# A change to a kernel

A Trainium2 kernel in raw Bass. Each change is traced through the code before it is run; then its result is given, and at the end why.

## The inputs

From the reference program:

~~~python
kernel_name = 'mk_macaron_d1_jaxref_r4_6a38c8'
~~~

The reference program's inputs, by name, type and shape:

~~~text
L0_attn_resid: float32 [2, 1024, 1024]
L0_attn_Wq: float32 [1024, 1024]
L0_attn_Wk: float32 [1024, 256]
L0_attn_Wv: float32 [1024, 256]
L0_attn_Wo: float32 [1024, 1024]
L0_ffn_gate_w: float32 [8, 1024]
L0_ffn_base_w: float32 [1024, 1024]
L0_ffn_base_b: float32 [1024]
L0_ffn_lora_A: float32 [8, 16, 1024]
L0_ffn_lora_B: float32 [8, 1024, 16]
~~~

## The kernel

This version passes the check below. Parts that the changes do not touch are left out, as marked.

~~~python
from contextlib import ExitStack
import numpy as np
import concourse.bass as bass
from concourse import mybir
F32 = mybir.dt.float32
F32R = mybir.dt.float32r
BF16 = mybir.dt.bfloat16
U32 = mybir.dt.uint32
ALU = mybir.AluOpType
ACT = mybir.ActivationFunctionType
P = 128
B, T, D = 2, 1024, 1024
N = B * T
KC = D // P
NT = N // P
HALF = 512
NH, NKV, DH = 32, 8, 32
G = NH // NKV
NG = B * NKV
E, R = 8, 16
ER = E * R
WIDE = D + ER + E
# ... lines 23 to 25 left out
def split_products(pe, out, stat_hi, stat_lo, mov_hi, mov_lo, start, stop):
    pe.matmul(out, stat_hi, mov_hi, start=start, stop=False)
    pe.matmul(out, stat_hi, mov_lo, start=False, stop=False)
    return pe.matmul(out, stat_lo, mov_hi, start=False, stop=stop)
# ... lines 30 to 32 left out
def ffn_weights(nc, ctx, name):
    def pair(n, shape):
        return [ctx.enter_context(nc.sbuf_tensor(f"{name}_{n}_{part}", shape, F32R)) for part in ("hi", "lo")]
# ... lines 36 to 39 left out
def ffn_stage(nc, name, x_src, x_dst, base_b, consts, ident, chunk_loaded, prep=None, attn=None):
# ... lines 41 to 43 left out
    with ExitStack() as ctx:
        def sb(n, shape, dt):
            return ctx.enter_context(nc.sbuf_tensor(f"{name}_{n}", shape, dt))
        def sem(n):
            return ctx.enter_context(nc.semaphore(f"{name}_{n}"))
        fw = ffn_weights(nc, ctx, name)
        (wt_hi, wt_lo), (bt_hi, bt_lo) = fw["wt"], fw["bt"]
        if prep:
            early = prep["early"]
# ... lines 53 to 58 left out
            wq_hi, wq_lo = prep["wq"]
# ... lines 60 to 65 left out
        hT_hi = sb("hT_hi", [P, 2, KC, P], F32R)
        hT_lo = sb("hT_lo", [P, 2, KC, P], F32R)
# ... lines 68 to 87 left out
        expert = sb("expert", [P, E], F32)
        ps = attn["ps"] if attn else ctx.enter_context(nc.psum_tensor(f"{name}_ps", [P, 8, HALF], F32))
        hT_ps = ps[:, 0:2, :].rearrange("p a (c n) -> p (a c) n", n=P)
        PARTS = [slice(0, 400), slice(400, 800), slice(800, D)]
# ... lines 92 to 114 left out
        x_loaded = [sem(f"x_loaded{s}") for s in range(4)]
# ... lines 116 to 123 left out
        if attn:
            ctx_loaded = [sem(f"ctx_loaded{s}") for s in range(2)]
            wo_done = sem("wo_done")
            wo_added = sem("wo_added")
        passed = sem("passed")
        const_loaded = sem("const_loaded")
        if prep:
            ident_loaded = sem("ident_loaded")
        CONSTS = 16
# ... lines 133 to 135 left out
        w_lo_done = sem("w_lo_done")
        ln_step = sem("ln_step")
        std_ready = sem("std_ready")
        h_ready = sem("h_ready")
        h_turned = sem("h_turned")
        hT_hi_done = sem("hT_hi_done")
        hT_lo_done = sem("hT_lo_done")
        gl_done = sem("gl_done")
        route = sem("route")
        exp_done = sem("exp_done")
# ... lines 146 to 155 left out
        def x_wait(eng, i, u):
            eng.wait_ge(x_loaded[u % 4], (i + u // 4) * 16 + 16)
        def first_tile(t):
            return isinstance(t, int) and t == 0
        def load_x(eng, t, s):
            eng.dma_start(x_ring[:, s, :], x_src[bass.ds(t * P, P), :]).then_inc(x_loaded[s], 16)
        def load_bias(eng):
            eng.dma_start(half_bias[:], base_b.rearrange("(a n) -> a n", a=1).broadcast_to([P, D])).then_inc(bias_loaded, 16)
        def load_ctx(eng, t, par):
            for part, src in enumerate((attn["ctx_hi"], attn["ctx_lo"])):
                eng.dma_start(ctxT[par][:, part, :, :].bitcast(F32), src[bass.ds(t, 1), :, :, :].rearrange("t c p n -> p (t c) n")).then_inc(ctx_loaded[par], 16)
        def run_tiles(eng, step):
            for u in range(2 if prep else 0, 4):
                step(0, u, u, 3)
            with eng.Fori(1, NT // 4 - 1, 1) as i:
                for u in range(4):
                    step(i, 4 * i + u, u, 3)
            for u in range(4):
                step(NT // 4 - 1, NT - 4 + u, u, 3 - u)
        def early_tile(t):
            return t - (NT - 4) if prep and isinstance(t, int) and t >= NT - 4 else None
        def wq_piece(part, i, u):
            return flat((wq_hi, wq_lo)[part])[:, bass.ds((4 * i + u) * PIECE, PIECE)]
        block = ctx.enter_context(nc.Block())
        @block.sync
        def _(sp):
            if prep:
                sp.dma_start(ident[:], consts["identity"]).then_inc(ident_loaded, 16)
            load_x(sp, 0, 0)
# ... lines 185 to 191 stand in the diff
                        load_x(sp, 1, 1)
                    if c in RAW_FREE:
                        sp.wait_ge(w_lo_done, RAW_FREE[c])
                    if c == KC - 1:
                        load_x(sp, 2, 2)
                    if c < KC:
                        sp.dma_start(raw_view(c), prep["ffn_w"][c, :, :]).then_inc(chunk_loaded[c], 16)
                    else:
                        sp.dma_start(raw_view(c)[:, 0:D], prep["ffn_bt"]).then_inc(chunk_loaded[c], 16)
                    if c == 3:
                        sp.dma_start(expert[:], consts["expert"]).then_inc(const_loaded, 16)
                load_bias(sp)
            if attn:
                for c in range(KC):
                    if c == 5:
                        load_x(sp, 2, 2)
# ... lines 208 to 213 stand in the diff
                if attn and more >= 2 and not first_tile(t):
                    sp.wait_ge(wo_done, 2 * t + 2)
                    load_ctx(sp, t + 2, u % 2)
                if more >= 3:
                    s = (u + 3) % 4
                    sp.wait_ge(stored[s], (i + (u + 3) // 4) * 16 + (16 if s == 3 else 0))
                    load_x(sp, t + 3, s)
                if early_tile(t) is not None:
                    sp.wait_ge(stored[u], 16 + (16 if u == 3 else 0))
                    sp.dma_start(early[:, u, :], x_dst[u * P:(u + 1) * P, :]).then_inc(early_loaded, 16)
                if prep:
                    sp.wait_ge(wq_lo_done, 4 * i + (u + 1))
                    sp.dma_start(wq_raw[:, u % 2, :], prep["Wq"][bass.ds((2 * i + u // 2) * P, P), (u % 2) * PIECE:(u % 2 + 1) * PIECE]).then_inc(wq_loaded[u % 2], 16)
                    half = slice((u % 2) * P // 2, (u % 2 + 1) * P // 2)
                    sp.dma_start(prep["copy"]["wt"][bass.ds(2 * i + u // 2, 1), half, :].rearrange("c p n -> (c p) n"),
                                 prep["ffn_w"][bass.ds(2 * i + u // 2, 1), half, :].rearrange("c p n -> (c p) n")).then_inc(copy_stored, 16)
                sp.wait_ge(ffn_added, 3 * t + 6)
                sp.dma_start(x_dst[bass.ds(t * P, P), :], x_ring[:, u, :]).then_inc(stored[u], 16)
            if prep:
                for u in range(2):
                    step(0, u, u, 3)
            run_tiles(sp, step)
            for s in range(4):
                sp.wait_ge(stored[s], 16 * (NT // 4) + (16 if s == 3 else 0))
            if prep:
                sp.wait_ge(copy_stored, 16 * (1 + NT))
        @block.gpsimd
# ... lines 241 to 246 stand in the diff
            with pool.Fori(0, NT // 4, 1) as i:
                for u in range(4):
                    pool.wait_ge(h_ready, 4 * i + u + 1)
                    pool.tensor_tensor(x_ring[:, u, :], x_ring[:, u, :], half_bias[:], ALU.add).then_inc(bias_added, 1)
                    if prep:
                        pool.wait_ge(wq_hi_done, 4 * i + (u + 1))
                        pool.tensor_tensor(wq_piece(1, i, u), wq_raw[:, u % 2, :], wq_piece(0, i, u).bitcast(F32),
                                           ALU.subtract).then_inc(wq_lo_done, 1)
        @block.tensor
        def _(pe):
            pe.sem_inc(ffn_added, 3)
# ... lines 258 to 271 stand in the diff
            def turn_h(t):
                pe.wait_ge(h_ready, t + 1)
                pe.wait_ge(hT_lo_done, t)
                if not isinstance(t, int) or t > 0:
                    pe.wait_ge(lowT_lo_done, t)
                    pe.wait_ge(ffn_added, 3 * t)
                for c in range(KC):
                    last = pe.transpose(hT_ps[:, c, :], h[:, c * P:(c + 1) * P], ident[:])
                last.then_inc(h_turned, 1)
            def base(t, par, part, landing=False):
                cols = slice(PARTS[part].start, WIDE if part == 2 else PARTS[part].stop)
                out = ps[:, 2 + part + (par if part == 2 else 0), 0:cols.stop - cols.start]
                if part < 2:
                    pe.wait_ge(ffn_added, 3 * t + part + 1)
                else:
                    pe.wait_ge(hT_lo_done, t + 1)
                    if not isinstance(t, int) or t > 0:
                        pe.wait_ge(ffn_added, 3 * t)
                for c in range(KC):
                    if landing:
                        pe.wait_ge(w_lo_done, c + 1)
                    last = split_products(pe, out, hT_hi[:, par, c, :], hT_lo[:, par, c, :],
                                          wt_hi[:, c, cols], wt_lo[:, c, cols], c == 0, part == 2 and c == KC - 1)
                if part == 2:
                    last.then_inc(gl_done, 1)
            def pair_chunk(t, c, parts):
                pe.wait_ge(hT_lo_done, t + 1)
                pe.wait_ge(w_lo_done, c + 1)
                for part in parts:
                    cols = slice(PARTS[part].start, WIDE if part == 2 else PARTS[part].stop)
                    last = split_products(pe, pair_ps[t][part], hT_hi[:, t, c, :], hT_lo[:, t, c, :],
                                          wt_hi[:, c, cols], wt_lo[:, c, cols], c == 0, part == 2 and c == KC - 1)
                    if part == 2 and c == KC - 1:
                        last.then_inc(gl_done, 1)
            def turn_low(t, more):
                pe.wait_ge(low_ready, t + 1)
                if more:
                    pe.wait_ge(hT_lo_done, t + 2)
# ... lines 310 to 315 stand in the diff
                                   part == 2, True).then_inc(ffn_done, 1)
            def project(t, u, banks, added):
                par = u % 2
                pe.wait_ge(ctx_loaded[par], 32 * (t // 2) + 32)
                for half in range(2):
                    if added is not None:
                        pe.wait_ge(wo_added, added + half)
                    cols = slice(half * HALF, (half + 1) * HALF)
                    for c in range(KC):
                        last = split_products(pe, banks[:, half, :], ctxT[par][:, 0, c, :], ctxT[par][:, 1, c, :],
                                              wo_hi[:, c, cols], wo_lo[:, c, cols], c == 0, c == KC - 1)
                    last.then_inc(wo_done, 1)
            if attn:
# ... lines 329 to 333 left out
            if prep:
# ... lines 335 to 355 left out
                pe.wait_ge(w_lo_done, KC + 1)
# ... lines 357 to 359 left out
                pe.wait_ge(ffn_added, 6)
                turn_low(1, False)
                turn_h(2)
                lora(1, 1)
# ... lines 364 to 370 stand in the diff
                    turn_h(t + 1)
                base(t, u % 2, 0)
                turn_low(t, more >= 1)
                if attn and more >= 2 and not first_tile(t):
                    project(t + 2, u + 2, wo_ps, 2 * t + 5)
                base(t, u % 2, 1)
                lora(t, u % 2)
                if more >= 1:
                    base(t + 1, (u + 1) % 2, 2)
            run_tiles(pe, step)
        @block.scalar
        def _(act):
            def high_weight(c):
                act.wait_ge(chunk_loaded[c], 16)
                if c < KC:
                    act.activation(wt_hi[:, c, :], raw_view(c), ACT.Copy, scale=0.5).then_inc(w_hi_done, 1)
                else:
                    act.activation(bt_hi[:], raw_view(c)[:, 0:D], ACT.Copy, scale=2.0).then_inc(w_hi_done, 1)
            def gap_exp(t):
                act.wait_ge(route, ROUTE * t + 3)
                act.activation(expgap[:], gap[:], ACT.Exp, scale=2.0).then_inc(exp_done, 1)
            def high_lowT(t):
                act.wait_ge(low_turned, t + 2)
                act.activation(lowT_hi[:], turned_low(t), ACT.Copy).then_inc(lowT_hi_done, 1)
            def high_wq(i, u):
                act.wait_ge(wq_loaded[u % 2], (2 * i + u // 2) * 16 + 16)
                act.activation(wq_piece(0, i, u), wq_raw[:, u % 2, :], ACT.Copy).then_inc(wq_hi_done, 1)
            def high_hT(t, par):
                act.wait_ge(h_turned, t + 1)
                act.activation(hT_hi[:, par, :, :], hT_ps, ACT.Copy).then_inc(hT_hi_done, 1)
# ... lines 401 to 442 left out
            def step(i, t, u, more):
                gap_exp(t)
                act.wait_ge(ffn_done, 3 * t + 1)
                if more >= 1:
                    high_hT(t + 1, (u + 1) % 2)
                high_lowT(t)
                if more >= 2:
                    deviation(t + 2)
                if early_tile(t) is not None:
                    act.wait_ge(early_step, 4 * u + 3)
                    act.activation(early_std[:], early_mv[:, 1:2], ACT.Sqrt, bias=eps[:, 0:1]).then_inc(early_std_ready, 1)
                if prep:
                    high_wq(i, u)
            run_tiles(act, step)
        @block.vector
        def _(dve):
# ... lines 459 to 511 left out
            def add_projection(i, t, u, banks=wo_ps):
                x_wait(dve, i, u)
                for half in range(2):
                    cols = slice(half * HALF, (half + 1) * HALF)
                    dve.wait_ge(wo_done, 2 * t + half + 1)
                    dve.tensor_tensor(x_ring[:, u % 4, cols], banks[:, half, :], x_ring[:, u % 4, cols],
                                      ALU.add).then_inc(wo_added, 1)
            def early_norm(j):
                tile = early[:, j, :]
# ... lines 521 to 529 left out
            def layer_norm(i, t, u):
                moments(i, t, u)
                normalize(t, u)
            def low_landed(c):
                dve.wait_ge(w_hi_done, c + 1)
# ... lines 535 to 541 stand in the diff
                dve.tensor_tensor(lowT_lo[:], turned_low(t), lowT_hi[:].bitcast(F32), ALU.subtract).then_inc(lowT_lo_done, 1)
            def add_ffn(t, u):
                dve.wait_ge(bias_added, t + 1)
                dve.wait_ge(gl_done, t + 1)
                dve.tensor_tensor(x_ring[:, u, PARTS[2]], part_ps(2, u % 2), x_ring[:, u, PARTS[2]],
                                  ALU.add).then_inc(last_added, 1)
                for part, cols in enumerate(PARTS):
# ... lines 549 to 551 left out
                    dve.tensor_tensor(x_ring[:, u, cols], added_ps(part, t, u % 2), x_ring[:, u, cols],
                                      ALU.add).then_inc(ffn_added, 1)
            layer_norm(0, 0, 0)
            if prep:
# ... lines 556 to 567 left out
                dve.wait_ge(const_loaded, CONSTS)
# ... lines 569 to 577 left out
            else:
                low_landed(0)
                low_landed(1)
                low_hT(0, 0)
                add_projection(0, 1, 1)
# ... lines 583 to 593 stand in the diff
                    low_hT(t + 1, (u + 1) % 2)
                low_lowT(t)
                if more >= 2:
                    if attn and not first_tile(t):
                        add_projection(i, t + 2, u + 2)
                    layer_norm(i, t + 2, u + 2)
                if early_tile(t) is not None:
                    early_norm(u)
                add_ffn(t, u)
            run_tiles(dve, step)
def qkv_stage(nc, x_src, wq, early, w, consts, ident, scr):
    NCH = T // HALF
    TC = HALF // P
    KV = NKV * DH
    WRAW = 4
    NO = KC + KV // P
    with ExitStack() as ctx:
        def sb(n, shape, dt):
            return ctx.enter_context(nc.sbuf_tensor(f"qkv_{n}", shape, dt))
        def sem(n):
            return ctx.enter_context(nc.semaphore(f"qkv_{n}"))
        wq_hi, wq_lo = wq
        wkv_hi = sb("wkv_hi", [P, KC, 2 * KV], F32R)
        wkv_lo = sb("wkv_lo", [P, KC, 2 * KV], F32R)
        wkv_raw = sb("wkv_raw", [P, WRAW, 2 * KV], F32)
        hT_hi = sb("hT_hi", [P, NCH, KC, HALF], F32R)
        hT_lo = sb("hT_lo", [P, NCH, KC, HALF], F32R)
        x_ring = early[:, 0:2, :]
        h = early[:, 2, :]
# ... lines 623 to 627 left out
        cos = sb("cos", [P, T], F32)
        sin = sb("sin", [P, T], F32)
        rot = early[:, 3, :].rearrange("p (a n) -> p a n", n=HALF)
        rope = sb("rope", [P, 2, HALF], F32)
        rope_hi = sb("rope_hi", [P, 2, HALF], F32R)
# ... lines 633 to 639 stand in the diff
        const_loaded = sem("const_loaded")
        CONSTS = 2 * 16
        eps_set = sem("eps_set")
        wkv_hi_done = sem("wkv_hi_done")
        wkv_lo_done = sem("wkv_lo_done")
        ln_step = sem("ln_step")
        std_ready = sem("std_ready")
        h_ready = sem("h_ready")
        h_turned = sem("h_turned")
        hT_hi_done = sem("hT_hi_done")
        hT_lo_done = sem("hT_lo_done")
        proj_done = sem("proj_done")
        cos_done = sem("cos_done")
        swapped = sem("swapped")
        sin_done = sem("sin_done")
        rope_done = sem("rope_done")
        hi_done = sem("hi_done")
        lo_done = sem("lo_done")
        out_stored = [sem(f"out_stored{s}") for s in range(2)]
        v_done = sem("v_done")
        v_copied = sem("v_copied")
        v_stored = [sem(f"v_stored{s}") for s in range(2)]
        k_rows = scr["k_hi"].rearrange("n r t -> (n r) t"), scr["k_lo"].rearrange("n r t -> (n r) t")
        block = ctx.enter_context(nc.Block())
        def run_chunks(eng, step):
            with eng.Fori(0, B - 1, 1) as b:
                for ch in range(NCH):
                    step(b, ch, True)
            for ch in range(NCH):
                step(B - 1, ch, ch + 1 < NCH)
        @block.sync
        def _(sp):
            def load_x(t, slot):
                sp.wait_ge(h_ready, t + 1)
                sp.dma_start(x_ring[:, slot, :], x_src[bass.ds(t * P, P), :]).then_inc(x_loaded[slot], 16)
            sp.dma_start(cos[:], consts["rope_cos"]).then_inc(const_loaded, 16)
            sp.dma_start(sin[:], consts["rope_sin"]).then_inc(const_loaded, 16)
            for j in range(KC):
                if j >= WRAW:
                    sp.wait_ge(wkv_lo_done, j - WRAW + 1)
                for cols, src in ((slice(0, KV), w["Wk"]), (slice(KV, 2 * KV), w["Wv"])):
                    sp.dma_start(wkv_raw[:, j % WRAW, cols], src[j * P:(j + 1) * P, :]).then_inc(wkv_loaded[j % WRAW], 16)
            sp.wait_ge(h_turned, TC + 1)
            with sp.Fori(TC // 2, NT // 2, 1) as i:
                for slot in range(2):
# ... lines 685 to 730 stand in the diff
                    t = ch * TC + s
                    pe.wait_ge(v_copied, b * (NCH * TC) + (t + 1))
                    for c in range(KC):
                        tok = slice(s * P, (s + 1) * P)
# ... lines 735 to 741 stand in the diff
                act.wait_ge(ln_step, b * (4 * NCH * TC) + (4 * t + 4))
                act.activation(std[:], mv[:, 1:2], ACT.Sqrt, bias=eps[:, 0:1]).then_inc(std_ready, 1)
            def high_hT(b, t, early=False):
# ... lines 745 to 751 stand in the diff
                act.activation(rope_hi[:, g % 2, :], rope[:, g % 2, :], ACT.Copy).then_inc(hi_done, 1)
            def store_out(b, g):
                ch, o = g // NO, g % NO
                cols = slice(ch * HALF, (ch + 1) * HALF)
                act.wait_ge(hi_done, b * (NCH * NO) + (g + 1))
                act.wait_ge(lo_done, b * (NCH * NO) + (g + 3))
                for part, buf in enumerate((rope_hi, rope_lo)):
                    q_group = scr[("q_hi", "q_lo")[part]][bass.ds(b * NKV + o % KC, 1), ch, :, :]
                    rows = q_group.rearrange("n r t -> (n r) t") if o < KC \
                        else k_rows[part][bass.ds(b * KV + (o - KC) * P, P), cols]
                    act.dma_start(rows, buf[:, g % 2, :].bitcast(F32)).then_inc(out_stored[g % 2], 16)
            def store_v(b, t):
                act.wait_ge(v_copied, b * (NCH * TC) + (t + 3))
                dst = scr["v"][bass.ds(b * NKV, NKV), t * P:(t + 1) * P, :].rearrange("n t d -> t n d")
                act.dma_start(dst, v_out[:, t % 2, :].rearrange("p (n d) -> p n d", d=DH)).then_inc(v_stored[t % 2], 16)
            act.wait_ge(eps_set, 1)
            for t in range(TC):
                high_hT(0, t, early=True)
            for j in range(KC):
                act.wait_ge(wkv_loaded[j % WRAW], 32 * (j // WRAW + 1))
                act.activation(wkv_hi[:, j, :], wkv_raw[:, j % WRAW, :], ACT.Copy).then_inc(wkv_hi_done, 1)
            def step(b, ch, more):
                act.wait_ge(v_done, b * (NCH * TC) + (ch * TC + 1))
                for o in range(NO):
                    g = ch * NO + o
                    if more and o % 2 == 0 and o // 2 < TC:
                        deviation(b, (ch + 1) * TC + o // 2)
                    if o >= 1:
                        high_out(b, g - 1)
                    if o >= 2:
                        store_out(b, g - 2)
                    if more and o % 2 == 1 and o // 2 < TC:
                        high_hT(b, (ch + 1) * TC + o // 2)
                for s in range(TC):
                    t = ch * TC + s
                    act.wait_ge(v_done, b * (NCH * TC) + (t + 2))
                    act.wait_ge(v_stored[t % 2], b * (NCH * TC * 8) + (t // 2) * 16 + 16)
                    act.activation(v_out[:, t % 2, :], ps[:, 6 + t % 2, 0:KV], ACT.Copy).then_inc(v_copied, 1)
                    if s == 0:
                        high_out(b, ch * NO + NO - 1)
                    elif s < 3:
                        store_out(b, ch * NO + NO - 3 + s)
                    store_v(b, t)
            run_chunks(act, step)
            for s in range(2):
                act.wait_ge(out_stored[s], B * NCH * NO * 16 + 16)
                act.wait_ge(v_stored[s], B * NCH * TC * 8 + 16)
# ... lines 799 to 804 stand in the diff
                                   ALU.subtract).then_inc(wkv_lo_done, 1)
            pool.wait_ge(const_loaded, CONSTS)
            def low_part(b, g):
                pool.wait_ge(hi_done, b * (NCH * NO) + (g + 1))
                pool.tensor_tensor(rope_lo[:, g % 2, :], rope[:, g % 2, :], rope_hi[:, g % 2, :].bitcast(F32),
                                   ALU.subtract).then_inc(lo_done, 1)
            with pool.Fori(0, B, 1) as b:
                for g in range(NCH * NO):
                    cols = slice((g // NO) * HALF, (g // NO + 1) * HALF)
                    pool.wait_ge(swapped, b * (NCH * NO) + (g + 1))
                    pool.tensor_tensor(rot[:, g % 2, :], rot[:, g % 2, :], sin[:, cols], ALU.mult).then_inc(sin_done, 1)
                    if g % NO >= 1:
                        low_part(b, g - 1)
                    if g % NO == NO - 1:
                        low_part(b, g)
        @block.vector
        def _(dve):
            def moments(b, t):
                dve.wait_ge(x_loaded[t % 2], b * (NCH * TC * 8) + 16 * (t // 2 + 1))
                dve.wait_ge(ln_step, 4 * (b * (NCH * TC) + t) + 1)
                for half in range(2):
                    dve.bn_stats(stats[:, half, :], x_ring[:, t % 2, half * HALF:(half + 1) * HALF]).then_inc(ln_step, 1)
                dve.wait_ge(h_ready, b * (NCH * TC) + (t + 2))
                wait_apart(dve, ln_step, 4 * (b * (NCH * TC) + t) + 3, passed)
                dve.bn_aggr(mv[:], stats[:, :, :].rearrange("p a b -> p (a b)")).then_inc(ln_step, 1)
            def normalize(b, t):
                tile = b * (NCH * TC) + t
                dve.wait_ge(std_ready, tile + 1)
                dve.reciprocal(rstd[:], std[:]).then_inc(ln_step, 1)
                dve.wait_ge(ln_step, 4 * tile + 5)
# ... lines 835 to 841 stand in the diff
            def rope_sum(b, g):
                dve.wait_ge(sin_done, b * (NCH * NO) + (g + 1))
                dve.wait_ge(cos_done, b * (NCH * NO) + (g + 5))
                dve.tensor_tensor(rope[:, g % 2, :], rope[:, g % 2, :], rot[:, g % 2, :], ALU.add).then_inc(rope_done, 1)
            swap = [(i + DH // 2) % DH for i in range(DH)]
            for t in range(TC):
                low_hT(0, t, early=True)
            dve.wait_ge(const_loaded, CONSTS)
            def step(b, ch, more):
                cols = slice(ch * HALF, (ch + 1) * HALF)
                for o in range(NO):
                    g = ch * NO + o
                    bank = ps[:, 2 + g % 4, :]
                    if more and o % 2 == 0 and o // 2 < TC:
                        moments(b, (ch + 1) * TC + o // 2)
                        normalize(b, (ch + 1) * TC + o // 2)
                    dve.wait_ge(proj_done, b * (NCH * NO) + (g + 1))
                    wait_apart(dve, rope_done, b * (NCH * NO) + (g + 1), passed)
                    dve.stream_shuffle(rot[:, g % 2, :], bank, swap).then_inc(swapped, 1)
                    dve.wait_ge(lo_done, b * (NCH * NO) + (g + 1))
                    dve.tensor_tensor(rope[:, g % 2, :], bank, cos[:, cols], ALU.mult).then_inc(cos_done, 1)
                    if o >= 1:
                        rope_sum(b, g - 1)
                    if more and o % 2 == 1 and o // 2 < TC:
                        low_hT(b, (ch + 1) * TC + o // 2)
                rope_sum(b, ch * NO + NO - 1)
            run_chunks(dve, step)
def attention_stage(nc, consts, ident, scr, wo, wo_src, shared, ps):
    NQ = T // P
    QH = NQ // 2
    RING = 3
    SLOTS = 4
    BANKS = 3
    PROBS = 6
# ... lines 876 to 885 left out
    with ExitStack() as ctx:
        def sb(n, shape, dt):
            return ctx.enter_context(nc.sbuf_tensor(f"at_{n}", shape, dt))
        def sem(n):
            return ctx.enter_context(nc.semaphore(f"at_{n}"))
# ... lines 891 to 914 left out
        const_loaded = sem("const_loaded")
# ... lines 916 to 920 left out
        ctx_loaded = [sem(f"ctx_loaded{t}") for t in range(2)]
        slot_filled = sem("slot_filled")
        slot_read = sem("slot_read")
# ... lines 924 to 926 left out
        exp_done = sem("exp_done")
# ... lines 928 to 938 left out
        NU = len(units)
# ... lines 940 to 954 left out
        def spread(items, weights, spaces):
            places = [[] for _ in spaces]
            done, at = 0.0, 0
# ... lines 958 to 967 left out
        OPEN = at_a + 4
# ... lines 969 to 974 left out
        early = rows[OPEN + 8:OPEN + 20]
# ... lines 976 to 986 left out
        number = {}
# ... lines 988 to 1065 left out
        def _(pool):
# ... lines 1067 to 1070 left out
            def mask(n, u):
                tile = probs[:, u % PROBS, :, 0:P]
                wait_apart(pool, exp_done, NU * G * n + (G * (u + 1) + BANKS), passed)
                pool.affine_select(out=tile, in_=tile, compare_op=ALU.is_ge, fill=0.0, base=0,
                                   pattern=[[0, G], [1, P]], channel_multiplier=-1).then_inc(mask_done, 1)
# ... lines 1076 to 1083 left out
            def add(n, u):
                pool.wait_ge(exp_done, NU * G * n + (G * (u + 1) + BANKS))
                if u == ADDED[1]:
                    pool.wait_ge(unit_done, NU * n + NU)
# ... lines 1088 to 1098 left out
            for n in range(NG):
                for u in range(NU):
                    a = ahead(n, u)
                    if a and a[1] in diagonal:
                        mask(*a)
                    if n and u == 2:
# ... lines 1105 to 1115 stand in the diff
            divide(NG - 1, 1)
            low(NG - 1, 1)
            pool.wait_ge(wo_lo_done, NG + 1)
        @block.tensor
        def _(pe):
            for count, start in ((slot_read, SLOTS), (exp_done, BANKS), (unit_done, NU), (added_done, ADDS), (recipT_done, 1),
                                 (ctx_copied, 1), (recip_done, 1), (mult_done, 1), (rows_loaded[0], 16),
                                 (rows_loaded[1], 16), (ctx_stored[0], 16), (ctx_stored[1], 16)):
                pe.sem_inc(count, start)
            pe.wait_ge(const_ready, 3)
            pe.wait_ge(const_loaded, 16)
            def slot_item(m, it, all_read=False):
                q, nm = number[m, it], m % RING
                if it == rows[0] and m:
                    pe.wait_ge(stacks_loaded[nm], m // RING * LOADS + LOADS)
                pe.wait_ge(slot_read, q + (SLOTS if all_read else 1))
# ... lines 1132 to 1149 left out
            def products(n, u):
# ... lines 1151 to 1159 left out
                for g in range(G):
                    last = pe.matmul(ctx_ps[g * DH:(g + 1) * DH, at], vs[:, n % RING, j, :], probs[:, u % PROBS, g, 0:z - a],
                                     start=j == 0, stop=u in LAST)
                last.then_inc(unit_done, 1)
            def sums(n, half):
# ... lines 1165 to 1172 left out
                for u in APART[half]:
                    a, z = queries(u)
                    for g in range(G):
                        last = pe.matmul(out[g * DH:(g + 1) * DH, a - half * HALF:z - half * HALF], ones[:],
                                         probs[:, u % PROBS, g, 0:z - a], start=u == 0, stop=u in LAST)
                last.then_inc(slot_filled, 1)
            pe.wait_ge(early_loaded, 6 * 16)
            for n in range(NG):
                for u in range(NU):
                    if n == 0 and u in (0, QH):
# ... lines 1183 to 1187 left out
                        for x, items in enumerate(BETWEEN[half]):
                            scores(0, u + x // G, x % G)
# ... lines 1190 to 1192 left out
                    for g, items in enumerate(portions(n, u)):
                        if a:
                            scores(*a, g)
                        for m, it in items:
                            slot_item(m, it, n == NG - 1)
                    if u in LAST:
                        sums(n, LAST[u])
# ... lines 1200 to 1208 stand in the diff
                                          wo[0][:, c, cols], wo[1][:, c, cols], c == 0, c == KC - 1)
        @block.scalar
        def _(act):
            def negative(n, half):
                q = number[n, (TURN_A, TURN_B)[half]]
                act.wait_ge(slot_filled, q + 1)
                act.wait_ge(rows_loaded[half], ROW_LOADS * n + 16)
                act.activation(neg_hi[:, half, :], slot_ps[q % SLOTS][0:G * QH, 0:P], ACT.Copy, scale=-1.0).then_inc(neg_hi_done, 1)
            def exps(n, u, g):
                a, z = queries(u)
                if g == 0:
                    v, earlier = (u - PROBS, 1) if u >= PROBS else (u - PROBS + NU, 0)
                    act.wait_ge(unit_done, NU * n + (NU * earlier + 1 + (v if v in ADDED else LAST_OF[units[v][0]])))
                    if v in ADDED:
                        act.wait_ge(added_done, ADDS * n + (ADDS * earlier + max(v - ADDED[0], 1)))
                act.wait_ge(scores_done, NU * G * n + (u * G + g + 1))
                act.activation(probs[:, u % PROBS, g, 0:z - a], score_ps[(u * G + g) % BANKS][:, 0:z - a], ACT.Exp,
                               scale=SCALE).then_inc(exp_done, 1)
            def copy_chunk(n, half):
                act.wait_ge(unit_done, NU * n + (NU + (QH, NU)[half]))
                act.wait_ge(clo_done, 2 * n + (half + 1))
                act.activation(ctxn[:, half, :], ctx_ps, ACT.Copy).then_inc(ctx_copied, 1)
            def high(n, half):
                act.wait_ge(mult_done, 2 * n + (half + 2))
                act.wait_ge(ctx_stored[half], 32 * n + 16)
                act.activation(ctx_hi[:, half, :], ctxn[:, half, :], ACT.Copy).then_inc(chi_done, 1)
            def high_wo(n):
                act.wait_ge(wo_loaded, 16 * n + 16)
                act.activation(wo_piece(0, n), wo_raw[:], ACT.Copy).then_inc(wo_hi_done, 1)
# ... lines 1238 to 1315 left out
def build(nc, ins, consts, out):
# ... lines 1317 to 1326 left out
    copy = {k: nc.dram_tensor(f"copy_{k}", shape, F32).ap() for k, shape in (("wt", (KC, P, WIDE)), ("bt", (P, D)))}
    whole = ExitStack()
    ident = whole.enter_context(nc.sbuf_tensor("ident", [P, P], F32))
    chunk_loaded = [whole.enter_context(nc.semaphore(f"chunk_loaded{c}")) for c in range(KC + 1)]
    with ExitStack() as ctx:
        wq = [ctx.enter_context(nc.sbuf_tensor(f"wq_{part}", [P, KC, D], F32R)) for part in ("hi", "lo")]
        early = ctx.enter_context(nc.sbuf_tensor("early", [P, 4, D], F32))
        ffn_stage(nc, "f1", x, x1, base_b, consts, ident, chunk_loaded, prep={"wq": wq, "early": early, "Wq": ins["L0_attn_Wq"], "copy": copy, **raw})
        qkv_stage(nc, x1, wq, early, attn_w, consts, ident, scr)
    with ExitStack() as ctx:
        wo = [ctx.enter_context(nc.sbuf_tensor(f"wo_{part}", [P, KC, D], F32R)) for part in ("hi", "lo")]
        shared = ctx.enter_context(nc.sbuf_tensor("shared", [P, 2, 2, KC, P], F32R))
        ps = ctx.enter_context(nc.psum_tensor("ps", [P, 8, HALF], F32))
        attention_stage(nc, consts, ident, scr, wo, ins["wo_rows"], shared, ps)
        ffn_stage(nc, "f2", x1, y, base_b, consts, ident, chunk_loaded,
                  attn={"wo": wo, "ctxT": shared, "ps": ps, "ffn_w": copy["wt"], "ffn_bt": copy["bt"],
# ... lines 1343 to 1368 left out
def kernel(**inputs):
# ... lines 1370 to 1372 left out
    arrays, ins, consts = {}, {}, {}
# ... lines 1374 to 1382 left out
~~~

## The check

Each version is built for the chip and then run in the instruction-level simulator with its race detector on. The run must end, and the outputs must be finite and agree with the reference within bounds. A version can fail by a data race, a semaphore race, a deadlock, NaN or inf, wrong values, a read of memory that it has not written, or a refusal by the build. The simulator fills memory that was never written with NaN and refuses most reads of bytes that still belong to an earlier tile. The race detector takes semaphore waits and drains, with what follows from them, as order. Queue order serves between TensorE's matmuls and transposes, except in the row-tile case below; on another engine it does not order a compute instruction's write after an earlier compute instruction's read, whatever the distance. It also counts as data races, when nothing orders them, two engines on one PSUM bank and 32-partition quadrant, reads included; two matmuls from different row tiles of one tiling mode into one bank and quadrant; and two Pool instructions in which different Q7 cores both read or both write the same 16 partitions, the cores being counted from each operand's start partition. A wait on an engine's compute instruction covers its earlier compute instructions. Most reads of SBUF or PSUM bytes last written under another tensor's name are refused, padding included.

## Change 1, to the kernel above

~~~diff
--- before.py
+++ after.py
@@ -185,7 +185,6 @@
             if attn:
                 load_ctx(sp, 2, 0)
                 load_x(sp, 1, 1)
-                sp.dma_start(expert[:], consts["expert"]).then_inc(const_loaded, 16)
             if prep:
                 for c in range(KC + 1):
                     if c == 1:
@@ -208,6 +207,7 @@
                     sp.dma_start(wt_lo[:, c, :].bitcast(F32), attn["ffn_w"][c, :, :]).then_inc(chunk_loaded[c], 16)
                 sp.dma_start(bt_lo[:].bitcast(F32), attn["ffn_bt"]).then_inc(chunk_loaded[KC], 16)
                 load_bias(sp)
+                sp.dma_start(expert[:], consts["expert"]).then_inc(const_loaded, 16)
             if prep:
                 sp.dma_start(prep["copy"]["bt"], prep["ffn_bt"]).then_inc(copy_stored, 16)
             def step(i, t, u, more):
@@ -241,6 +241,12 @@
         def _(pool):
             pool.memset(eps[:], EPS).then_inc(eps_set, 1)
             pool.sem_inc(stored[3], 16)
+            if attn:
+                pool.sem_inc(wo_added, 2)
+                pool.sem_inc(wo_done, 2)
+                for loaded in ctx_loaded:
+                    pool.sem_inc(loaded, 32)
+                pool.wait_ge(w_lo_done, KC + 1)
             pool.wait_ge(bias_loaded, 16)
             pool.tensor_scalar(half_bias[:], half_bias[:], 0.5, None, ALU.mult).then_inc(bias_ready, 1)
             pool.wait_ge(bias_ready, 1)
@@ -258,14 +264,8 @@
             pe.sem_inc(low_turned, 1)
             pe.sem_inc(lowT_lo_done, 1)
             pe.sem_inc(ffn_done, 1)
-            if attn:
-                pe.sem_inc(wo_added, 2)
-                pe.sem_inc(wo_done, 2)
-                for loaded in ctx_loaded:
-                    pe.sem_inc(loaded, 32)
             if prep:
                 pe.sem_inc(wq_lo_done, 2)
-            if prep:
                 pe.wait_ge(ident_loaded, 16)
                 for _ in range(WARM):
                     pe.transpose(ps[:, 7, 0:P], ident[:], ident[:])
@@ -310,6 +310,8 @@
                 pe.transpose(turned_low(t), low_s[:], ident[:]).then_inc(low_turned, 1)
             def lora(t, par):
                 pe.wait_ge(lowT_lo_done, t + 2)
+                if attn and first_tile(t):
+                    pe.wait_ge(w_lo_done, KC + 1)
                 for part, cols in enumerate(PARTS):
                     out = added_ps(part, t, par)
                     split_products(pe, out, lowT_hi[:], lowT_lo[:], bt_hi[:, cols], bt_lo[:, cols],
@@ -364,7 +366,6 @@
                 base(2, 0, 2)
             else:
                 base(0, 0, 2, True)
-                pe.wait_ge(w_lo_done, KC + 1)
                 pe.wait_ge(wo_added, 2 + 6)
             def step(i, t, u, more):
                 if more >= 1:
@@ -535,7 +536,6 @@
                 lo, hi, scale = (wt_lo[:, c, :], wt_hi[:, c, :], 0.5) if c < KC else (bt_lo[:], bt_hi[:], 2.0)
                 dve.scalar_tensor_tensor(lo, lo.bitcast(F32), scale, hi.bitcast(F32), ALU.mult, ALU.subtract).then_inc(w_lo_done, 1)
             if attn:
-                dve.wait_ge(const_loaded, CONSTS)
                 add_projection(0, 0, 0, first_ps)
             def low_lowT(t):
                 dve.wait_ge(lowT_hi_done, t + 1)
@@ -583,11 +583,11 @@
                 low_landed(2)
                 low_landed(3)
                 layer_norm(0, 1, 1)
-                for c in range(4, 7):
+                for c in range(4, KC):
                     low_landed(c)
                 add_projection(0, 2, 2, first_ps)
-                for c in range(7, KC + 1):
-                    low_landed(c)
+                low_landed(KC)
+                dve.wait_ge(const_loaded, CONSTS)
             def step(i, t, u, more):
                 routing(t, u % 2)
                 if more >= 1:
@@ -633,7 +633,7 @@
         rope_lo = sb("rope_lo", [P, 2, HALF], F32R)
         v_out = sb("v_out", [P, 2, KV], F32)
         ps = ctx.enter_context(nc.psum_tensor("qkv_ps", [P, 8, HALF], F32))
-        turned_ps = [ps[:, 2 * i:2 * i + 2, :].rearrange("p a (c n) -> p (a c) n", n=P) for i in range(2)]
+        turned_ps = [ps[:, 2 * i:2 * i + 2, :].rearrange("p a (c n) -> p (a c) n", n=P) for i in range(TC)]
         wkv_loaded = [sem(f"wkv_loaded{s}") for s in range(WRAW)]
         x_loaded = [sem(f"x_loaded{s}") for s in range(2)]
         passed = sem("passed")
@@ -685,46 +685,44 @@
                     load_x(2 * i + slot, slot)
         @block.tensor
         def _(pe):
-            pe.sem_inc(h_ready, 2 + TC)
-            pe.sem_inc(ln_step, 4 * TC)
-            pe.sem_inc(std_ready, TC)
-            for loaded in x_loaded:
-                pe.sem_inc(loaded, 16 * TC // 2)
-            pe.sem_inc(cos_done, 4)
-            pe.sem_inc(rope_done, 2)
-            pe.sem_inc(lo_done, 2)
-            pe.sem_inc(v_copied, 2)
-            for first_free in (hT_lo_done, h_turned, v_done, ln_step):
-                pe.sem_inc(first_free, 1)
-            for first_free in out_stored + v_stored:
-                pe.sem_inc(first_free, 16)
             def turn_h(b, t, first_tiles=False):
                 tile = b * (NCH * TC) + t
-                pe.wait_ge(h_ready, tile + 3)
                 if not first_tiles:
+                    pe.wait_ge(h_ready, tile + 3)
                     pe.wait_ge(hT_lo_done, tile + 1)
-                elif t:
-                    pe.wait_ge(hT_lo_done, t)
-                hT_ps = turned_ps[t % 2 if first_tiles else 0]
+                hT_ps = turned_ps[t if first_tiles else 0]
                 rows = early[:, t, :] if first_tiles else h
                 for c in range(KC):
                     last = pe.transpose(hT_ps[:, c, :], rows[:, c * P:(c + 1) * P], ident[:])
                 last.then_inc(h_turned, 1)
             for t in range(TC):
                 turn_h(0, t, first_tiles=True)
-            def step(b, ch, more):
+            def by_pairs(outs):
+                for pair in range(2):
+                    pe.wait_ge(hT_lo_done, TC // 2 * (pair + 1) + 1)
+                    toks = slice(pair * (HALF // 2), (pair + 1) * (HALF // 2))
+                    for o in outs:
+                        cols = slice(o * P, (o + 1) * P)
+                        for c in range(KC):
+                            last = split_products(pe, ps[:, 2 + o, toks], wq_hi[:, c, cols], wq_lo[:, c, cols],
+                                                  hT_hi[:, 0, c, toks], hT_lo[:, 0, c, toks], c == 0, c == KC - 1)
+                        if pair:
+                            last.then_inc(proj_done, 1)
+            by_pairs(range(2))
+            def step(b, ch, more, done=0):
                 pe.wait_ge(hT_lo_done, b * (NCH * TC) + ((ch + 1) * TC + 1))
                 for o in range(NO):
                     g = ch * NO + o
                     if o == KC:
                         pe.wait_ge(wkv_lo_done, KC)
-                    pe.wait_ge(cos_done, b * (NCH * NO) + (g + 1))
-                    wh, wl = (wq_hi, wq_lo) if o < KC else (wkv_hi, wkv_lo)
-                    cols = slice((o % KC) * P, (o % KC + 1) * P)
-                    for c in range(KC):
-                        last = split_products(pe, ps[:, 2 + g % 4, :], wh[:, c, cols], wl[:, c, cols],
-                                              hT_hi[:, ch, c, :], hT_lo[:, ch, c, :], c == 0, c == KC - 1)
-                    last.then_inc(proj_done, 1)
+                    if o >= done:
+                        pe.wait_ge(cos_done, b * (NCH * NO) + (g + 1))
+                        wh, wl = (wq_hi, wq_lo) if o < KC else (wkv_hi, wkv_lo)
+                        cols = slice((o % KC) * P, (o % KC + 1) * P)
+                        for c in range(KC):
+                            last = split_products(pe, ps[:, 2 + g % 4, :], wh[:, c, cols], wl[:, c, cols],
+                                                  hT_hi[:, ch, c, :], hT_lo[:, ch, c, :], c == 0, c == KC - 1)
+                        last.then_inc(proj_done, 1)
                     if more and o % 2 == 1 and o // 2 < TC:
                         turn_h(b, (ch + 1) * TC + o // 2)
                 for s in range(TC):
@@ -735,7 +733,9 @@
                         last = split_products(pe, ps[:, 6 + t % 2, 0:KV], hT_hi[:, ch, c, tok], hT_lo[:, ch, c, tok],
                                               wkv_hi[:, c, KV:2 * KV], wkv_lo[:, c, KV:2 * KV], c == 0, c == KC - 1)
                     last.then_inc(v_done, 1)
-            run_chunks(pe, step)
+            for b in range(B):
+                for ch in range(NCH):
+                    step(b, ch, b + 1 < B or ch + 1 < NCH, done=0 if b or ch else 2)
         @block.scalar
         def _(act):
             def deviation(b, t):
@@ -745,7 +745,7 @@
                 tile = b * (NCH * TC) + t
                 act.wait_ge(h_turned, tile + 2)
                 act.activation(hT_hi[:, (t // TC) % NCH, :, (t % TC) * P:(t % TC + 1) * P],
-                               turned_ps[t % 2 if early else 0], ACT.Copy).then_inc(hT_hi_done, 1)
+                               turned_ps[t if early else 0], ACT.Copy).then_inc(hT_hi_done, 1)
             def high_out(b, g):
                 act.wait_ge(rope_done, b * (NCH * NO) + (g + 3))
                 act.wait_ge(out_stored[g % 2], b * (NCH * NO * 16) + (g // 2) * 32 + 16)
@@ -799,6 +799,19 @@
         @block.gpsimd
         def _(pool):
             pool.memset(eps[:], EPS).then_inc(eps_set, 1)
+            for first_free in (hT_lo_done, h_turned, v_done, ln_step):
+                pool.sem_inc(first_free, 1)
+            pool.sem_inc(cos_done, 4)
+            pool.sem_inc(rope_done, 2)
+            pool.sem_inc(lo_done, 2)
+            pool.sem_inc(v_copied, 2)
+            for first_free in out_stored + v_stored:
+                pool.sem_inc(first_free, 16)
+            pool.sem_inc(h_ready, 2 + TC)
+            pool.sem_inc(ln_step, 4 * TC)
+            pool.sem_inc(std_ready, TC)
+            for loaded in x_loaded:
+                pool.sem_inc(loaded, 16 * TC // 2)
             for j in range(KC):
                 pool.wait_ge(wkv_hi_done, j + 1)
                 pool.tensor_tensor(wkv_lo[:, j, :], wkv_raw[:, j % WRAW, :], wkv_hi[:, j, :].bitcast(F32),
@@ -835,7 +848,7 @@
                 dve.wait_ge(h_turned, tile + 1)
                 dve.tensor_scalar(h, x_ring[:, t % 2, :], mv[:, 0:1], rstd[:, 0:1], ALU.subtract, ALU.mult).then_inc(h_ready, 1)
             def low_hT(b, t, early=False):
-                hT_ps = turned_ps[t % 2 if early else 0]
+                hT_ps = turned_ps[t if early else 0]
                 at = (slice(None), (t // TC) % NCH, slice(None), slice((t % TC) * P, (t % TC + 1) * P))
                 dve.wait_ge(hT_hi_done, b * (NCH * TC) + (t + 1))
                 dve.tensor_tensor(hT_lo[at], hT_ps, hT_hi[at].bitcast(F32), ALU.subtract).then_inc(hT_lo_done, 1)
@@ -1105,11 +1118,11 @@
                         divide(n - 1, 1)
                     if u in (3, 4, 6):
                         add(n, (5, 6, None, 7)[u - 3])
-                    if n and u == 8:
+                    if n and u == (9 if n == NG - 1 else 8):
                         low(n - 1, 1)
                     if u == 9:
                         divide(n, 0)
-                    if u == 8:
+                    if u == (9 if n == NG - 1 else 8):
                         low_wo(n)
                     if u == 11:
                         low(n, 0)
@@ -1200,9 +1213,9 @@
                     products(n, u)
             pe.wait_ge(ctx_loaded[0], 32)
             pe.wait_ge(wo_lo_done, NG + 1)
-            pe.wait_ge(exp_done, NU * G * NG + BANKS)
-            pe.wait_ge(slot_read, len(number) + SLOTS)
             for half in range(2):
+                if half:
+                    pe.wait_ge(slot_read, len(number) + SLOTS)
                 cols = slice(half * HALF, (half + 1) * HALF)
                 for c in range(KC):
                     last = split_products(pe, ps[:, 2 + half, :], shared[:, 0, 0, c, :], shared[:, 0, 1, c, :],
~~~

### Trace

1. Diff, hunk by hunk.
- ffn sync: the `expert` load in the attn case moves after `load_bias` (`const_loaded` +16).
- ffn pool: takes the attn starts `wo_added` 2, `wo_done` 2, `ctx_loaded[0..1]` 32 from PE, then waits `w_lo_done` KC+1 = 9.
- ffn PE: those starts are removed and the two `if prep` blocks are merged.
- `lora`: gains `w_lo_done` 9 at tile 0. The same wait after `base(0, 0, 2, True)` goes.
- ffn DVE: `const_loaded` wait moves to the prologue's end, and `low_landed(7)` moves before `add_projection(0, 2, 2, first_ps)`.
- qkv PSUM: `turned_ps` has four pairs, banks 0-7. `turn_h`, `high_hT` and `low_hT` index it by t for early tiles.
- qkv PE: all starting increments leave. First tiles lose their waits, `by_pairs(range(2))` is added, and chunks are unrolled.
- qkv pool: receives the starting increments after the `eps` memset.
- attention: `low(n-1,1)` and `low_wo` move to u = 9 in the last n. The final projection drops the `exp_done` wait and waits `slot_read` only for half 1.

2. `expert`: does any read precede its load? The printed DVE order puts `const_loaded` 16 before `run_tiles`, whose `routing` comes first. The DMA is the only +16 printed for attn, so the wait stands for it.

3. `lora(0, 0)` reads `bt_hi`, `bt_lo`. Its new wait of 9 follows `low_landed(8)`, which itself waited `w_hi_done` 9. `base(0, 0, 0)` and `base(0, 0, 1)` read chunks 0-7, and `base(0, 0, 2, True)` already waited 1 through 8. Later tiles follow on PE. `first_tile(0)` is true because `run_tiles` passes the int 0.

4. Pool waits for `w_lo_done` 9 before the bias: is there a cycle? DVE reaches `low_landed(8)` after tile 0's and tile 1's norms and three projections. None of the printed ones waits `bias_added`; only `add_ffn` does. The chunk DMAs have no waits. Act's prologue is left out. Nothing printed closes a cycle.

5. `wo_done` now comes from Pool (+2) and PE. DVE's tile 0 waits for 1 and 2. Could PE's `project(1)` meet them? `project` first waits `ctx_loaded[1]` 32. The first other increments there are `load_ctx(3)`, issued after `wo_done` 4. Pool issues `wo_done` before `ctx_loaded`, so PE's increments follow Pool's. For tile 2, `ctx_loaded[0]` 64 needs Pool's 32 and both DMAs; `load_ctx(4)` waits `wo_done` 6. `wo_added` is incremented by DVE only after `wo_done` 1, which follows Pool's `wo_added`. The handover in this stage is ordered.

6. qkv, data first. Tiles 0-3 turn into banks 0-1, 2-3, 4-5, 6-7. `by_pairs` pair 0 writes banks 2 and 3, columns 0:256, after `hT_lo_done` 3; pair 1 writes 256:512 after 5. Does pair 1's start destroy pair 0? The Trainium skill's PSUM page says a first matmul clears bits over the bank, not data, and pair 0's groups are closed by then. `proj_done` rises only in pair 1, so DVE reads bank 2 while PE is in bank 3. g = 2 uses bank 4 after `hT_lo_done` 5, when tile 2 is read out.

7. `step(..., done=2)` skips o = 0, 1 but keeps `turn_h(0, 4)` at o = 1. `proj_done` counts 1, 2, then 3 at g = 2. There `cos_done` 3 needs Pool's 4, since DVE can have given at most 2. The unrolled `more` is True for (0,0), (0,1), (1,0) and False for (1,1), as in `run_chunks`.

8. Who gives `h_turned` now? Pool: `for first_free in (hT_lo_done, h_turned, v_done, ln_step): pool.sem_inc(first_free, 1)`. PE: `last.then_inc(h_turned, 1)` for t = 0..3. Act waits `pe`'s tile by `act.wait_ge(h_turned, tile + 2)`: 2, 3, 4, 5. Is PE held behind Pool? For first tiles `turn_h` now has no wait at all, and nothing waits before it on PE. All four PE increments can happen before Pool's single one.

9. Act's wait for 2 can be met by Pool's start plus tile 0, or by tile 0 plus tile 1 with Pool's still to come. The same holds for 3 and 4. Only 5 needs all. Does `act.wait_ge(eps_set, 1)` close this? It is raised by the memset, which stands before the `sem_inc` lines on Pool, so it does not cover them. In the version before, PE made the start itself ahead of its transposes, so value 2 always meant start plus tile 0.

10. The same shape on `hT_lo_done`: Pool +1, DVE +1 per tile. PE's pair 0 waits 3, met by Pool plus tiles 0, 1 or by tiles 0, 1, 2. DVE's tile 2 waits `hT_hi_done` 3, behind Act's `h_turned` 4, which PE's four can meet alone. So it is open as well. In either case the needed tiles are among those counted, so the data remain right; the fault is in the semaphores, not the bytes.

11. The other starts. `x_loaded[0]` 48 at tile 4 needs Pool's 32 plus one load; tile 6's load waits `h_ready` 7, after DVE's tile 4. `ln_step` 17 needs both Pool increments, and DVE's own follow it. `std_ready` 5 needs 4 + 1. `rope_done` 1 and `lo_done` 1 can only be Pool's. `v_done` 1 precedes every PE `v_done` through the rope chain. These hold.

12. Attention: the final half 0 writes bank 2 without the `exp_done` wait. The waits in `products` and the bank map are left out, so no fault is shown. At u = 9 `low(n-1,1)` still precedes `divide(n, 0)`.

13. Weighing: the values are expected to be right and no deadlock is visible. The riskiest item is step 8. Unordered increments from Pool and PE on `h_turned` let Act's waits for 2, 3 and 4 be met in different ways, with no line closing it. It comes early in the qkv stage, before anything doubtful in attention. The forecast is a semaphore race; the residual chance is that the detector accepts it.

Verdict before the run: it fails with a semaphore race (chance of passing: 22 in 100).

### Result

The version failed with a semaphore race.

~~~text
SemaphoreRace: Activation (I-4434) waits for semaphore $164 qkv_h_turned >= 2, which can be met by PE (I-2829) (incremented it to 1), Pool (I-4884) (incremented it to 2) and also by PE (I-2829) (incremented it to 1), PE (I-2837) (incremented it to 3), PE (I-2845) (incremented it to 4): on hardware the wait may pass after either.
~~~

## Trying a fix

Steps 8 to 10 found it: qkv_h_turned >= 2 for Activation I-4434 is met by Pool's start (I-4884) plus tile 0 (PE I-2829), or by PE's I-2829 and I-2837 without Pool. hT_lo_done shares the slip; both starts belong on PE before its transposes.

~~~diff
--- before.py
+++ after.py
@@ -686,4 +686,6 @@
         @block.tensor
         def _(pe):
+            for first_free in (hT_lo_done, h_turned):
+                pe.sem_inc(first_free, 1)
             def turn_h(b, t, first_tiles=False):
                 tile = b * (NCH * TC) + t
@@ -800,5 +802,5 @@
         def _(pool):
             pool.memset(eps[:], EPS).then_inc(eps_set, 1)
-            for first_free in (hT_lo_done, h_turned, v_done, ln_step):
+            for first_free in (v_done, ln_step):
                 pool.sem_inc(first_free, 1)
             pool.sem_inc(cos_done, 4)
~~~

PE's start now precedes every PE increment of h_turned, and DVE's increments of hT_lo_done follow it through Act, so each wait counts one order only. Totals stay equal and no wait is added, so no deadlock is expected. The other Pool starts looked ordered when recounted. The main risk is a second fault hidden so far, likely in the attention tail, where the exp_done wait went. Chance of passing: 77 in 100.

The patched version passed the check.

The patched version passed, though it was not run on a chip. The run confirms that with both starts on PE no wait is left ambiguous, and the concern about the attention tail did not come true in the check. The patch cures the fault with no added wait. It gives up moving two of qkv's starts off PE. The cause was shown by one run for `h_turned`; `hT_lo_done` was mended in the same patch, so no run tested that half alone. Pool's other starts stay as the change set them.

## Why change 1 failed

The rule comes from the message: different sets of unordered increments must not be able to meet one wait. An increment that a wait did not count is safe when it is ordered after the wait or after the increments that were counted; Pool's start had neither order. Before the change, PE made the start itself ahead of its transposes, so its own order protected these lines.

On a chip this wait would likely do no harm (not run). Value 2 means start plus tile 0, or tiles 0 and 1. The PSUM and TensorE pages of the Trainium skill say matmuls complete in program order, and transposes are matmuls, so tile 0 has landed either way. The waits for 3 and 4 work alike, and 5 needs every increment.

The trace in hindsight. Steps 8 and 9 decided it and hold: no wait was left on PE's first tiles, and Pool's start was unordered with them. Step 10 named a second instance, `hT_lo_done` at 3. No message shows it, and the patch mends it together with the first. The failing run stopped in qkv and so did not test the attention doubts. The patched version passed with the dropped `exp_done` wait of step 12, the `expert` move and `by_pairs` all in place, so the check found no fault in them. Steps 4 and 12 leaned on left-out lines, and step 5 on a tile 1 projection that is not printed.

To carry over. When a semaphore's starting increment moves to another engine, check that each engine that also increments it is held behind that start; if it is not, list every set of increments that reaches each early wait value, above all where the same change removes waits.
